# A change to a kernel

A Trainium2 kernel in Tile for eight cores. Each change is traced through the code before it is run; then its result is given, and at the end why.

## The inputs

From the reference program:

~~~python
kernel_name = 'mk_flamingo_gated_d1_seqx_r4_ba3ac8'
~~~

The reference program's inputs, by name, type and shape, before any split over the cores:

~~~text
x: bfloat16 [32, 128, 512]
ctx_2048: bfloat16 [32, 128, 512]
g_xattn: bfloat16 [1]
g_ffn: bfloat16 [1]
L0_xattn_Wq: bfloat16 [128, 128]
L0_xattn_bq: bfloat16 [128]
L0_xattn_Wk: bfloat16 [128, 128]
L0_xattn_bk: bfloat16 [128]
L0_xattn_Wv: bfloat16 [128, 128]
L0_xattn_bv: bfloat16 [128]
L0_ffn_rms_weight: bfloat16 [512]
L0_ffn_router_w: bfloat16 [512, 8]
L0_ffn_w_gate: bfloat16 [8, 512, 256]
L0_ffn_w_up: bfloat16 [8, 512, 256]
L0_ffn_w_down: bfloat16 [8, 256, 512]
L0_ffn_sw_gate: bfloat16 [512, 256]
L0_ffn_sw_up: bfloat16 [512, 256]
L0_ffn_sw_down: bfloat16 [256, 512]
~~~

## The kernel

This version passes the check below.

~~~python
import numpy as np
import ml_dtypes
import concourse.tile as tile
from concourse import mybir
A = mybir.AluOpType
AF = mybir.ActivationFunctionType
BF = mybir.dt.bfloat16
F32 = mybir.dt.float32
I32 = mybir.dt.int32
U32 = mybir.dt.uint32
ET = mybir.EngineType
AX = mybir.AxisListType
NB = 4
NE = 8
GROUPS = [[(0, 64), (64, 64)], [(0, 128)], [(0, 128)], [(0, 128)]]
BOUND = 64.0 * 4.0
def input_shard_spec():
    eight = ("core_a", "core_b", "hbm")
    return {"x": (eight, None, None), "ctx_2048": (eight, None, None)}
WARM = 13.7
FORCE = 3600
PREP = (0, 10, 26)
PPRIO = (0, 3.0, 0.9, 0.9)
LOOK_END = 200
LOOK = dict(DVE=0.7, POOL=0.7)
class Op:
    __slots__ = ("eng", "dur", "deps", "fn", "prio", "acq", "rel", "end", "start", "n", "lag", "use", "cols", "urgent", "tiled", "spare")
class Sched:
    HOP, SELF = 0.2, 0.1
    def __init__(self, res):
        self.t = dict(PE=8.8, ACT=8.8, DVE=8.8, POOL=8.8)
        self.free = {k: [0.0] * n for k, n in res.items()}
        self.held = {}
        self.ops, self.last = [], {}
        self.forced = self.tiled = False
        self.cols, self.filler, self.fill_until = [], None, 0.0
    def op(self, eng, dur, deps, fn, prio, acq=None, rel=None, lag=0.0, use=None, cols=0):
        o = Op()
        o.use, o.cols = use, cols
        o.eng, o.dur, o.fn, o.prio, o.acq, o.rel, o.lag = eng, dur, fn, prio, acq, rel, lag
        o.deps = [d for d in deps if d is not None]
        o.end = o.start = None
        o.tiled = callable(prio)
        o.urgent = not callable(prio) and prio < 1.0 and prio not in (0.5, 0.55) and not callable(dur)
        o.n = len(self.ops)
        self.ops.append(o)
        return o
    def load(self, t):
        o = Op()
        o.eng, o.end = "DMA", t
        return o
    def est(self, o):
        t = 0.0
        for d in o.deps:
            if d.end is None:
                return None
            t = max(t, d.end + (self.SELF if d.eng == o.eng else self.HOP))
        if o.acq is not None and o.acq not in self.held:
            f = sorted(x for x in self.free[o.acq[0]] if x is not None)
            spare = 1 if o.acq[1] == "p" and o.acq[2] > 0 else 0
            if len(f) <= spare:
                return None
            t = max(t, f[spare] + self.HOP)
        return t + o.lag
    def soon(self, o, depth=4):
        t = 0.0
        for d in o.deps:
            e = d.end
            if e is None:
                if depth == 0 or callable(d.dur):
                    return 1e9
                e = max(self.soon(d, depth - 1), self.t.get(d.eng, 0.0)) + d.dur
            t = max(t, e + (self.SELF if d.eng == o.eng else self.HOP))
        return t
    def fill(self, at, o, ready):
        t = self.t["PE"]
        if o.eng not in ("PE", "ALL") or t > self.fill_until:
            return False
        banks = [(x, i) for i, x in enumerate(self.free["G"]) if x is not None and x + self.HOP <= t]
        if not banks:
            return False
        gap = at - t
        have = sum(c for e, c in self.cols if e > t - 3.4)
        rate = 1200 if t < WARM else 1950
        switch = 0.1 if self.tiled else 0.0
        n = int(min(512, max(0.0, gap - switch) * rate)) // 64 * 64
        if n < 64 or have > 6000:
            if have > FORCE or t < WARM or o.eng != "PE" or o.cols >= 500 or self.forced:
                return False
            if ready is not None:
                return ready
            n, self.forced = 256, True
        self.filler(min(banks)[1], n)
        self.t["PE"] = t + switch + n / rate + 0.01
        self.tiled = False
        self.cols.append((self.t["PE"], n))
        self.last["PE"] = None
        return True
    def run(self):
        todo = list(self.ops)
        while todo:
            best = {}
            for o in todo:
                e = self.est(o)
                if e is not None:
                    engs = self.t if o.eng == "ALL" else (o.eng,)
                    at = max(e, max(self.t[k] for k in engs)) if o.eng != "ALL" else e
                    best.setdefault(o.eng, []).append((at, o))
            pick, held = None, []
            pr = lambda o, now: o.prio(now) if callable(o.prio) else o.prio
            for eng, c in best.items():
                t0 = min(at for at, _ in c)
                now = max(t0, self.t[eng]) if eng != "ALL" else t0
                c = sorted(((at, o) for at, o in c if at <= now + 1e-6), key=lambda z: (pr(z[1], now), z[1].n))
                at, o = c[0]
                if eng in LOOK and now < LOOK_END:
                    soon = [(self.soon(u), u.prio) for u in todo if u.eng == eng and u.urgent]
                    soon = [(e, p) for e, p in soon if now < e < now + LOOK[eng]]
                    o = None
                    for at, o_ in c:
                        d = o_.dur(self, at) if callable(o_.dur) else o_.dur
                        if not any(p < pr(o_, now) - 0.01 and e < at + d - 0.1 for e, p in soon):
                            o = o_
                            break
                    if o is None:
                        e = min(e for e, _ in soon)
                        at, o = min(((at, o_) for at, o_ in best[eng] if o_.urgent and now < at < now + LOOK[eng]), key=lambda z: z[0], default=(at, None))
                    if o is None:
                        held.append((e, c[0]))
                        continue
                if pick is None or at < pick[0]:
                    pick = (at, o)
            for e, z in held:
                if pick is None or (pick[0] > e and z[0] < pick[0]):
                    pick = z
            assert pick is not None, [(o.eng, o.n) for o in todo]
            at, o = pick
            bulky = [z for z in best.get("PE", []) if z[0] <= self.t["PE"] + 1e-6 and z[1].cols >= 500]
            got = self.fill(at, o, min(bulky, key=lambda z: (z[1].prio, z[1].n), default=None))
            if got is True:
                continue
            if got:
                at, o = got
            todo.remove(o)
            r = None
            if o.acq is not None:
                if o.acq not in self.held:
                    fr = self.free[o.acq[0]]
                    i = min((x, i) for i, x in enumerate(fr) if x is not None)[1]
                    fr[i] = None
                    self.held[o.acq] = i
                r = self.held[o.acq]
            elif o.rel is not None or o.use is not None:
                r = self.held[o.rel if o.rel is not None else o.use]
            dur = o.dur(self, at) if callable(o.dur) else o.dur
            if o.eng == "PE":
                if self.tiled and not o.tiled and at < self.t["PE"] + 0.1:
                    dur += 0.1
                self.tiled = o.tiled
                dur *= 1.6 if at < WARM else 1.0
                self.cols.append((at + dur, o.cols))
                self.forced = False
                if o.tiled:
                    have = sum(c for e, c in self.cols if e > at - 3.4)
                    alone = not any(x is not None and x + self.HOP < at + 0.1 for i, x in enumerate(self.free["S"]))
                    self.extra = []
                    if dur > 0.1 and alone and at > WARM and have < 5000:
                        self.extra = [(i, p) for i, p in o.spare if self.free["G"][i] is not None and self.free["G"][i] + self.HOP <= at]
                        self.cols.append((at + dur, 128 * len(self.extra)))
            o.start, o.end = at, at + dur
            o.fn(r)
            if o.rel is not None:
                self.free[o.rel[0]][self.held.pop(o.rel)] = o.end
            if o.eng == "ALL":
                for k in self.t:
                    self.t[k] = max(self.t[k], at) + 0.4
            else:
                self.t[o.eng] = o.end
                self.last[o.eng] = o
def _consts():
    p = np.arange(128)
    ident = np.eye(128, dtype=np.float32)
    ipad = np.zeros((128, 2, 4, 32), np.float32)
    for g in range(2):
        for j in range(4):
            for d in range(16):
                ipad[64 * g + 16 * j + d, g, j, d] = 1.0
    ones = np.ones((128, 128), np.float32)
    blk = (p[:, None] // 32 == np.arange(4)[None, :]).astype(np.float32)
    aug = (p % 32 == 16).astype(np.float32)[:, None]
    iota = np.tile(np.arange(8, dtype=np.float32)[None, :], (128, 1))
    return np.concatenate([ident, ipad.reshape(128, 256), ones, blk, aug, iota], axis=1)
def kernel(tc, ins, outs):
    nc = tc.nc
    out = outs[0]
    x, ctx = ins["x"], ins["ctx_2048"]
    ctab = _consts()
    NCONST = ctab.shape[1]
    table = nc.inline_tensor(ctab.astype(ml_dtypes.bfloat16))
    from contextlib import ExitStack
    with ExitStack() as es:
        cp = es.enter_context(tc.sbuf_pool(name="const", bufs=1))
        wk = es.enter_context(tc.sbuf_pool(name="work", bufs=2))
        pp = es.enter_context(tc.psum_pool(name="psum", bufs=1))
        Sb = [pp.tile([128, 2, 512], F32, name=f"S{i}") for i in range(2)]
        Ob = pp.tile([128, 4, 4, 17], F32, name="O")
        Gb = [pp.tile([128, 512], F32, name=f"G{i}")[:] for i in range(3)]
        def ctile(shape, dt, name):
            return cp.tile(shape, dt, name=name)
        cst = ctile([128, NCONST], BF, "cst")
        xs = [ctile([128, 512], BF, f"xs{b}") for b in range(NB)]
        cs = [ctile([128, 512], BF, f"cs{b}") for b in range(NB)]
        wqkv = [ctile([128, 128], BF, f"w{n}") for n in "qkv"]
        bqk = ctile([128, 2], BF, "bqk")
        bv = ctile([128, 1], BF, "bv")
        gts = ctile([128, 2], BF, "gts")
        rmsw = ctile([128, 4], BF, "rmsw")
        rw = ctile([128, 4, NE], BF, "rw")
        dma = nc.sync.dma_start
        with nc.allow_non_contiguous_dma("small vectors"):
            dma(out=xs[0][:], in_=x[0])
            dma(out=cst[:], in_=table[:, :])
            dma(out=wqkv[1][:], in_=ins["L0_xattn_Wk"][:, :])
            dma(out=wqkv[0][:], in_=ins["L0_xattn_Wq"][:, :])
            dma(out=bqk[:, 1:2], in_=ins["L0_xattn_bk"][:].unsqueeze(1))
            dma(out=cs[0][:], in_=ctx[0])
            dma(out=bqk[:, 0:1], in_=ins["L0_xattn_bq"][:].unsqueeze(1))
            dma(out=wqkv[2][:], in_=ins["L0_xattn_Wv"][:, :])
            dma(out=xs[1][:], in_=x[1])
            dma(out=cs[1][:], in_=ctx[1])
            dma(out=gts[:, 0:1], in_=ins["g_xattn"][:].partition_broadcast(128))
            dma(out=gts[:, 1:2], in_=ins["g_ffn"][:].partition_broadcast(128))
            dma(out=bv[:], in_=ins["L0_xattn_bv"][:].unsqueeze(1))
            dma(out=rmsw[:], in_=ins["L0_ffn_rms_weight"][:].rearrange("(k p) -> p k", p=128))
            dma(out=rw[:], in_=ins["L0_ffn_router_w"][:, :].rearrange("(k p) e -> p k e", p=128))
        for b in range(2, NB):
            dma(out=xs[b][:], in_=x[b])
            dma(out=cs[b][:], in_=ctx[b])
        wg, wu, wd = [None] * 9, [None] * 9, [None] * 9
        order = [8] + list(range(8))
        for e in order:
            wg[e] = ctile([128, 4, 256], BF, f"wg{e}")
            wu[e] = ctile([128, 4, 256], BF, f"wu{e}")
            wd[e] = ctile([128, 2, 512], BF, f"wd{e}")
            sg = ins["L0_ffn_sw_gate"][:, :] if e == 8 else ins["L0_ffn_w_gate"][e]
            su = ins["L0_ffn_sw_up"][:, :] if e == 8 else ins["L0_ffn_w_up"][e]
            sd = ins["L0_ffn_sw_down"][:, :] if e == 8 else ins["L0_ffn_w_down"][e]
            dma(out=wg[e][:], in_=sg.rearrange("(k p) f -> p k f", p=128))
            dma(out=wu[e][:], in_=su.rearrange("(k p) f -> p k f", p=128))
            dma(out=wd[e][:], in_=sd.rearrange("(k p) f -> p k f", p=128))
        ident = cst[:, 0:128]
        ipad = cst[:, 128:384].rearrange("p (g c) -> p g c", g=2)
        ones = cst[:, 384:512]
        blk = cst[:, 512:516]
        augc = cst[:, 516:517]
        iota8 = cst[:, 517:525]
        mhalf = ctile([128, 1], F32, "mhalf")
        warm = ctile([128, 1], F32, "warm")
        nc.vector.memset(mhalf[:], -0.5)
        nc.scalar.activation(warm[:], mhalf[:], AF.Exp)
        xn = [ctile([128, 512], BF, f"xn{b}") for b in range(NB)]
        qT = [ctile([128, 2, 512], BF, f"qT{b}") for b in range(NB)]
        kT = [ctile([128, 2, 512], BF, f"kT{b}") for b in range(NB)]
        va = [ctile([128, 4, 8, 17], BF, f"va{b}") for b in range(NB)]
        x1 = [ctile([128, 512], F32, f"x1_{b}") for b in range(NB)]
        On = [ctile([128, 4, 128], BF, f"On{b}") for b in range(NB)]
        hn = [ctile([128, 512], BF, f"hn{b}") for b in range(NB)]
        hT = [ctile([128, 4, 128], BF, f"hT{b}") for b in range(NB)]
        wde = [ctile([128, NE], BF, f"wde{b}") for b in range(NB)]
        aT = [ctile([128, 9, 2, 128], BF, f"aT{b}") for b in range(NB)]
        sq = [ctile([128, 2, 2, 512], BF, f"sq{b}") for b in range(2)] * 2
        lim = ctile([1, 1], F32, "lim")
        nc.vector.memset(lim[:], BOUND * BOUND)
        wqT = ctile([128, 2, 128], BF, "wqT")
        wkT = ctile([128, 2, 128], BF, "wkT")
        wvT = ctile([128, 128], BF, "wvT")
        qkb = ctile([128, 4], F32, "qkb")
        gt = ctile([128, 2], F32, "gt")
        gbv = ctile([128, 1], F32, "gbv")
        augf = ctile([128, 1], F32, "augf")
        sch = Sched(dict(S=2, G=3, O=1))
        op = sch.op
        blankw = ctile([128, 640], BF, "blankw")
        nc.vector.memset(blankw[:], 0.0)
        def filler(i, n):
            nc.tensor.matmul(Gb[i][:, 0:n], lhsT=blankw[:, 0:128], rhs=blankw[:, 128:128 + n], start=True, stop=True)
        sch.filler, sch.fill_until = filler, 1e9
        L = {}
        for i, n in enumerate(["x0", "cst", "wk", "wq", "bk", "c0", "bq", "wv", "x1", "c1", "gts", "gts", "bv", "rmsw", "rw", "x2", "c2", "x3", "c3"]):
            L[n] = sch.load(10.9 + 0.38 * i)
        for i, e in enumerate(order):
            for j, n in enumerate(("wg", "wu", "wd")):
                L[n, e] = sch.load(18.5 + 0.72 * (3 * i + j))
        nop = lambda r: None
        mm = nc.tensor.matmul
        V = nc.vector
        small = lambda shape, tag, dt=F32, bufs=4: wk.tile(shape, dt, tag=tag, name=tag, bufs=bufs)
        S0 = 0.5
        def w_mm(wt, i, ncol):
            rhs = cst[:, 128:384] if ncol == 256 else ident
            o1 = op("PE", 0.13, [L["cst"], L["w" + "qkv"[i]]], lambda r: mm(Gb[r][:, 0:ncol], lhsT=wqkv[i][:], rhs=rhs, start=True, stop=True), S0, acq=("G", "w", i), cols=ncol)
            dst = wt[:].rearrange("p a b -> p (a b)") if ncol == 256 else wt[:]
            if i == 0:
                return op("DVE", 0.33, [o1], lambda r: V.tensor_copy(dst, Gb[r][:, 0:ncol]), S0, rel=("G", "w", i))
            return op("ACT", 0.27, [o1], lambda r: nc.scalar.copy(dst, Gb[r][:, 0:ncol]), S0, rel=("G", "w", i))
        wk_ok = w_mm(wkT, 1, 256)
        wq_ok = w_mm(wqT, 0, 256)
        def bias(i):
            key = ("G", "b", i)
            def f_mm(r):
                for g in range(2):
                    mm(Gb[r][:, g:g + 1], lhsT=ipad[:, g, :], rhs=bqk[:, i:i + 1], start=True, stop=True)
            def f_fin(r):
                if i == 1:
                    V.tensor_scalar(qkb[:, 2:4], Gb[r][:, 0:2], augf[:, 0:1], None, op0=A.add)
                else:
                    V.tensor_copy(qkb[:, 0:2], Gb[r][:, 0:2])
            o = op("PE", 0.05, [L["cst"], L["bk" if i else "bq"]], f_mm, S0, acq=key)
            return op("DVE", 0.08, [o, aug_ok], f_fin, S0, rel=key)
        aug_ok = op("DVE", 0.07, [L["cst"]], lambda r: V.tensor_copy(augf[:], augc), S0)
        kb_ok = bias(1)
        qb_ok = bias(0)
        wv_ok = w_mm(wvT, 2, 128)
        o = op("ACT", 0.1, [L["gts"]], lambda r: nc.scalar.activation(gt[:], gts[:], AF.Tanh), 1.5)
        gt_ok = op("DVE", 0.1, [o, L["bv"]], lambda r: V.tensor_scalar(gbv[:], bv[:], gt[:, 0:1], None, op0=A.mult), 1.5)
        def blank(b):
            def f(r):
                nc.gpsimd.memset(va[b][:, :, :, 16:17], 1.0)
            def f2(r):
                for t in (On, hn, hT, wde):
                    V.memset(t[b][:], 0.0)
            if b == 0:
                op("DVE", 1.2, [], f2, 0)
            return op("POOL", 0.15, [], f, 0)
        blanks = [blank(b) for b in range(NB)]
        after, xb_ok = [None], {}
        def prep(b, prio, act):
            z = {}
            def f1(r):
                z["st"], z["mv"], z["ve"], z["rs"] = small([128, 6], "st1"), small([128, 2], "mv1"), small([128, 1], "ve1"), small([128, 1], "rs1")
                V.bn_stats(z["st"][:], xs[b][:])
            o = op("DVE", 0.6, [L["x%d" % b], after[-1]], f1, prio)
            o = op("DVE", 0.08, [o], lambda r: V.bn_aggr(z["mv"][:], z["st"][:]), prio)
            o = op("DVE", 0.07, [o], lambda r: V.tensor_scalar(z["ve"][:], z["mv"][:, 1:2], 1e-5, None, op0=A.add), prio)
            o = op("POOL", 0.5, [o], lambda r: nc.gpsimd.tensor_tensor(z["rs"][:], z["ve"][:], mhalf[:], A.pow), 0)
            xn_ok = op("DVE", 0.33, [o], lambda r: V.tensor_scalar(xn[b][:], xs[b][:], z["mv"][:, 0:1], z["rs"][:, 0:1], op0=A.subtract, op1=A.mult), prio)
            z["blank"] = blanks[b]
            xb_ok[b] = op("POOL", 1.15, [gt_ok, L["x%d" % b], after[-1]], lambda r: nc.gpsimd.tensor_tensor(x1[b][:], xs[b][:], gbv[:, 0:1].to_broadcast([128, 512]), A.add), 4.0 if b else 1.0)
            ok = {}
            def proj(which, g, on_act):
                wt, src, dst, c0 = (wqT, xn[b], qT[b], 0) if which == "q" else (wkT, cs[b], kT[b], 2)
                dep = [wq_ok, xn_ok] if which == "q" else [wk_ok, L["c%d" % b], after[-1]]
                key = ("G", "p", b, which, g)
                b_ok = qb_ok if which == "q" else kb_ok
                o = op("PE", 0.27, dep, lambda r: mm(Gb[r], lhsT=wt[:, g, :], rhs=src[:], start=True, stop=True), prio, acq=key, cols=512)
                bias = qkb[:, c0 + g:c0 + g + 1]
                if on_act:
                    ok[which, g] = op("ACT", 0.57, [o, b_ok], lambda r: nc.scalar.activation(dst[:, g, :], Gb[r], AF.Identity, bias=bias), prio, rel=key)
                else:
                    ok[which, g] = op("DVE", 0.66, [o, b_ok], lambda r: V.tensor_scalar(dst[:, g, :], Gb[r], bias, None, op0=A.add), prio, rel=key)
            proj("k", 0, act)
            proj("q", 0, False)
            prio += 0.05
            proj("k", 1, False)
            proj("q", 1, False)
            key = ("G", "p", b, "v")
            def fv_(r):
                for kc in range(4):
                    mm(Gb[r][:, kc * 128:kc * 128 + 128], lhsT=cs[b][:, kc * 128:kc * 128 + 128], rhs=wvT[:], start=True, stop=True)
            o = op("PE", 0.27, [wv_ok, L["c%d" % b], after[-1]], fv_, prio, acq=key, cols=512)
            ok["v"] = op("DVE", 0.6, [o, z["blank"]], lambda r: V.tensor_copy(va[b][:, :, :, 0:16], Gb[r].rearrange("p (k h d) -> p k h d", k=4, h=8)), prio, rel=key)
            def square(i, g, t, dep):
                return op("POOL", 1.05, [dep], lambda r: nc.gpsimd.tensor_tensor(sq[b][:, i, g, :], t[:, g, :], t[:, g, :], A.mult), prio)
            ok["mx"] = [square(1, 0, kT[b], ok["k", 0]), square(0, 0, qT[b], ok["q", 0]), square(1, 1, kT[b], ok["k", 1]), square(0, 1, qT[b], ok["q", 1])]
            return ok
        flags = {}
        def bound(b, deps, prio):
            m, m2 = ctile([128, 2], BF, f"nrm{b}"), ctile([1, 2], F32, f"nrmx{b}")
            flag = ctile([1, 1], I32, f"flag{b}")
            flags[b] = flag
            key, key2 = ("G", "bd", b), ("G", "be", b)
            def f_n2(r):
                for i in range(2):
                    for g in range(2):
                        for c in range(4):
                            c0 = 32 * i + 16 * g + 4 * c
                            mm(Gb[r][:, c0:c0 + 4], lhsT=sq[b][:, i, g, c * 128:c * 128 + 128], rhs=blk, start=True, stop=True)
            def f_m2(r):
                V.tensor_reduce(out=m[:], in_=Gb[r][:, 0:64].rearrange("p (i c) -> p i c", i=2), axis=AX.X, op=A.max)
            def f_tr(r):
                for i in range(2):
                    mm(Gb[r][0:1, 128 * i:128 * i + 128], lhsT=m[:, i:i + 1], rhs=ident, start=True, stop=True)
            def f_mm2(r):
                V.tensor_reduce(out=m2[:], in_=Gb[r][0:1, 0:256].rearrange("p (i c) -> p i c", i=2), axis=AX.X, op=A.max)
            def f_fl(r):
                V.scalar_tensor_tensor(flag[:], m2[:, 0:1], m2[:, 1:2], lim[:], op0=A.mult, op1=A.is_gt)
            o = op("PE", 0.41, deps, f_n2, prio, acq=key, cols=64)
            o = op("DVE", 0.14, [o], f_m2, prio, rel=key)
            o = op("PE", 0.14, [o], f_tr, prio, acq=key2, cols=256)
            o = op("DVE", 0.33, [o], f_mm2, prio, rel=key2)
            return op("DVE", 0.08, [o], f_fl, prio)
        def true_max(b):
            mx = small([128, 2, 4, 4], "mx")
            for g in range(2):
                for qc in range(4):
                    for j in range(4):
                        ps = Sb[j % 2][:, (j // 2) % 2, :]
                        mm(ps, lhsT=qT[b][32 * j:32 * j + 32, g, qc * 128:qc * 128 + 128], rhs=kT[b][32 * j:32 * j + 32, g, :], start=True, stop=True)
                        V.reduce_max(mx[:, g, qc, j:j + 1], ps, axis=AX.X)
            for g in range(2):
                ps = Sb[0][:, g, :]
                for qc in range(4):
                    nm = small([128, 4, 32], "nm", BF)
                    V.memset(nm[:], 0.0)
                    V.tensor_scalar(nm[:, :, 16:17], mx[:, g, qc, :].unsqueeze(2), -1.0, None, op0=A.mult)
                    mm(ps[:, qc * 128:qc * 128 + 128], lhsT=nm[:].rearrange("p a b -> p (a b)"), rhs=ident, start=True, stop=True)
                V.tensor_tensor(qT[b][:, g, :], qT[b][:, g, :], ps, A.add)
        Pt = {}
        scored = {}
        def score_mm(h, s):
            u, r, hh = h // 8, h // 2 % 4, h % 2
            b, g = divmod(u, 2)
            for i in range(2):
                j = 2 * hh + i
                mm(Sb[s][:, i, :], lhsT=kT[b][32 * j:32 * j + 32, g, r * 128:r * 128 + 128], rhs=qT[b][32 * j:32 * j + 32, g, :], start=True, stop=True)
        def exp_(h, s):
            nc.scalar.activation(Pt[h][:], Sb[s][:], AF.Exp, scale=0.25)
        def guard(bs):
            def f(r):
                fv = nc.values_load(flags[bs[-1]][0:1, 0:1], min_val=0, max_val=1)
                with tc.If(fv > 0):
                    for b in bs:
                        true_max(b)
                        if b == 0:
                            for h in sorted(scored, key=lambda h: h not in Pt):
                                score_mm(h, scored[h])
                                if h in Pt:
                                    exp_(h, scored[h])
            return f
        preps = {0: prep(0, 0.9, True)}
        flag_ok = {0: bound(0, preps[0]["mx"], 0.2)}
        guards = {0: op("ALL", 0.0, [flag_ok[0]], guard([0]), 0, lag=0.4)}
        for b in range(1, NB):
            preps[b] = None
        exps, avs, on_ok = {}, {}, {}
        def ffn_waits(now):
            return any(o.end is None and o.prio >= 4 and o.eng == "PE" and (lambda e: e is not None and e <= now)(sch.est(o)) for o in bulk)
        bulk = []
        def score_prio(now):
            if len([1 for e in exps.values() if e.end is not None]) < 24:
                return 0.5
            s = sch.free["S"]
            ok = [x for x in s if x is not None]
            pair = len(ok) == 2 and max(ok) + sch.HOP <= now
            lastS = getattr(sch.last.get("PE"), "prio", None) is score_prio
            if pair or lastS or not ffn_waits(now):
                return 0.5
            return 9.0
        def score_dur(sc, at):
            return 0.02 if sc.tiled and at < sc.t["PE"] + 0.05 else 0.37
        for h in range(64):
            u, r, hh = h // 8, h // 2 % 4, h % 2
            b, g = divmod(u, 2)
            if h in PREP:
                nb = PREP.index(h) + 1
                after.append(exps.get(h - 1))
                preps[nb] = prep(nb, PPRIO[nb], False)
                flag_ok[nb] = bound(nb, preps[nb]["mx"], 0.3)
                after.pop()
            if h in (16, 32, 48):
                guards[h // 16] = op("ALL", 0.0, [flag_ok[h // 16], exps[h - 3]], guard([h // 16]), 0, lag=0.1)
            def f_s(r_, h=h):
                if guards[0].end is None:
                    scored[h] = r_
                score_mm(h, r_)
                for i, p in sch.extra:
                    mm(Gb[i], lhsT=blankw[p:p + 32, 0:128], rhs=blankw[p:p + 32, 128:640], start=True, stop=True)
            def f_e(r_, h=h):
                Pt[h] = small([128, 2, 512], "P", BF, bufs=8)
                exp_(h, r_)
                if h == 63:
                    for s_ in range(2):
                        Gb.append(Sb[s_][:, 0, :])
                        sch.free["G"].append(exps[62 + s_].end)
            def f_a(r_, h=h, u=u, r=r, hh=hh, b=b, g=g):
                P = Pt.pop(h)
                for i in range(2):
                    j = 2 * hh + i
                    for qc in range(4):
                        first = h % 8 == 0 and i == 0 and qc == 0
                        last = h % 8 == 7 and i == 1 and qc == 3
                        mm(Ob[:, qc, j, :], lhsT=P[:, i, qc * 128:qc * 128 + 128], rhs=va[b][:, r, 4 * g + j, :], start=first, stop=last, skip_group_check=True)
            pk = preps[b]
            o = op("PE", score_dur, [pk["k", g], pk["q", g], exps.get(h - 2)] + ([guards[b]] if b else []), f_s, score_prio, acq=("S", h), cols=256)
            o2 = op("POOL", 0.0, [], nop, 0) if False else None
            o.spare = ((2, 0),) if h % 2 else ((0, 64), (1, 96))
            exps[h] = op("ACT", 0.91, [o, avs.get(h - 8)], f_e, 1.0, rel=("S", h))
            prev = avs.get(h - 1)
            avs[h] = op("PE", 0.19, [exps[h], pk["v"], guards[0], prev if h % 8 else None, avs.get(h - 8)], f_a, 0.45 if h < 16 else 1.0, acq=("O", u), cols=136)
            if h % 8 == 7:
                rc = {}
                def f_r(r_, rc=rc):
                    rc["t"] = small([128, 4, 4], "rc")
                    V.reciprocal(rc["t"][:], Ob[:, :, :, 16])
                def f_n(r_, rc=rc, b=b, g=g):
                    V.tensor_tensor(On[b][:, :, 64 * g:64 * g + 64].rearrange("p q (h d) -> p q h d", h=4), Ob[:, :, :, 0:16],
                                    rc["t"][:].unsqueeze(3).to_broadcast([128, 4, 4, 16]), A.mult)
                o = op("DVE", 0.17, [avs[h]], f_r, 0.5)
                on_ok[u] = op("DVE", 0.34, [o], f_n, 0.5, rel=("O", u))
        a_ok, x1_ok = {}, {}
        def group(b, t0, nt):
            u = (b, t0)
            rs_ = tk = slice(t0, t0 + nt)
            us = [2 * b] if nt == 64 and t0 == 0 else [2 * b + 1]
            c = 0.6 + 0.02 * b + 0.0001 * t0
            z = {}
            key = ("G", "t1", u)
            def f_t1(r):
                for qc in range(4):
                    mm(Gb[r][:, qc * 128:qc * 128 + 128], lhsT=On[b][:, qc, :], rhs=ident, start=True, stop=True)
            def f_x1(r):
                V.scalar_tensor_tensor(x1[b][rs_, :], Gb[r][rs_, :], gt[rs_, 0:1], x1[b][rs_, :], op0=A.mult, op1=A.add)
            def f_bn(r):
                z["st"], z["mv"], z["ve"], z["rs"] = small([128, 6], "st2"), small([128, 2], "mv2"), small([128, 1], "ve2"), small([128, 1], "rs2")
                V.bn_stats(z["st"][rs_, :], x1[b][rs_, :])
            o = op("PE", 0.27, [on_ok[i] for i in us] + [gt_ok, xb_ok[b]], f_t1, c, acq=key, cols=512)
            x_ok = op("DVE", 0.66, [o], f_x1, c, rel=key)
            o = op("DVE", 0.6, [x_ok], f_bn, c)
            o = op("DVE", 0.08, [o], lambda r: V.bn_aggr(z["mv"][rs_, :], z["st"][rs_, :]), c)
            o = op("DVE", 0.07, [o], lambda r: V.tensor_scalar(z["ve"][rs_, :], z["mv"][rs_, 1:2], 1.0 + 1e-6, 1e-11, op0=A.mult, op1=A.add), c)
            o = op("POOL", 0.5, [o], lambda r: nc.gpsimd.tensor_tensor(z["rs"][rs_, :], z["ve"][rs_, :], mhalf[rs_, :], A.pow), 0)
            h_ok = op("DVE", 0.45, [o, preps[b]["v"]], lambda r: V.tensor_scalar(hn[b][rs_, :], x1[b][rs_, :], z["mv"][rs_, 0:1], z["rs"][rs_, 0:1], op0=A.subtract, op1=A.mult), c)
            x1_ok[u] = x_ok
            key2 = ("G", "t2", u)
            def f_t2(r):
                for kc in range(4):
                    mm(Gb[r][:, kc * nt:kc * nt + nt], lhsT=hn[b][:, kc * 128:kc * 128 + 128], rhs=ident[:, tk], start=True, stop=True)
            def f_hT(r):
                V.tensor_tensor(hT[b][:, :, tk], Gb[r][:, 0:4 * nt].rearrange("p (k t) -> p k t", k=4), rmsw[:].unsqueeze(2).to_broadcast([128, 4, nt]), A.mult)
            o = op("PE", 0.14 * nt / 64, [h_ok], f_t2, c, acq=key2, cols=4 * nt)
            hT_ok = op("DVE", 0.34 * nt / 64 - 0.07 * (nt > 64), [o, L["rmsw"]], f_hT, c, rel=key2)
            key3 = ("G", "lg", u)
            def f_lg(r):
                for kc in range(4):
                    mm(Gb[r][:, 0:8], lhsT=hT[b][:, kc, :], rhs=rw[:, kc, :], start=(kc == 0), stop=(kc == 3))
            def f_m8(r):
                for n, w, dt in (("m8", 8, F32), ("ix", 8, U32), ("ixf", 8, F32), ("d", 4, F32), ("oh", 8, F32)):
                    z[n] = small([128, w], n, dt)
                V.max(z["m8"][rs_, :], Gb[r][rs_, 0:8])
            o = op("PE", 0.1, [hT_ok, L["rw"]], f_lg, c, acq=key3, cols=32)
            m_ok = op("DVE", 0.08, [o], f_m8, c, use=key3)
            i_ok = op("DVE", 0.08, [m_ok], lambda r: V.max_index(z["ix"][rs_, :], z["m8"][rs_, :], Gb[r][rs_, 0:8]), c, rel=key3)
            o = op("DVE", 0.07, [m_ok], lambda r: V.tensor_tensor(z["d"][rs_, 0:1], z["m8"][rs_, 0:1], z["m8"][rs_, 1:2], A.subtract), c)
            o = op("ACT", 0.1, [o], lambda r: nc.scalar.activation(z["d"][rs_, 1:2], z["d"][rs_, 0:1], AF.Tanh, scale=0.5), 0)
            i_ok = op("DVE", 0.07, [i_ok], lambda r: V.tensor_copy(z["ixf"][rs_, 0:2], z["ix"][rs_, 0:2]), c)
            o1 = op("DVE", 0.07, [o], lambda r: V.tensor_scalar(z["d"][rs_, 2:3], z["d"][rs_, 1:2], 0.25, 0.25, op0=A.mult, op1=A.add), c)
            o2 = op("DVE", 0.07, [o], lambda r: V.tensor_scalar(z["d"][rs_, 3:4], z["d"][rs_, 1:2], -0.25, 0.25, op0=A.mult, op1=A.add), c)
            def f_oh(r):
                V.tensor_scalar(z["oh"][rs_, :], iota8[rs_, :], z["ixf"][rs_, 0:1], z["d"][rs_, 2:3], op0=A.is_equal, op1=A.mult)
            def f_oh2(r):
                z["oh2"] = small([128, 8], "oh2")
                V.tensor_scalar(z["oh2"][rs_, :], iota8[rs_, :], z["ixf"][rs_, 1:2], z["d"][rs_, 3:4], op0=A.is_equal, op1=A.mult)
            o1 = op("DVE", 0.195, [o1, i_ok], f_oh, c)
            o2 = op("DVE", 0.195, [o2, i_ok], f_oh2, c)
            o = op("DVE", 0.07, [o1, o2], lambda r: V.tensor_tensor(wde[b][rs_, :], z["oh"][rs_, :], z["oh2"][rs_, :], A.add), c)
            wb_ok, per = [], 512 // nt
            w_ok = o
            for i in range(NE // per):
                q = {}
                def f_D(r, q=q, i=i):
                    q["D"] = small([128, per, nt], "Dg", BF, bufs=3)
                    nc.gpsimd.tensor_tensor(q["D"][:], ident[:, tk].unsqueeze(1).to_broadcast([128, per, nt]), wde[b][:, per * i:per * i + per].unsqueeze(2).to_broadcast([128, per, nt]), A.mult)
                o = op("POOL", 1.0, [w_ok], f_D, 0.5)
                key4 = ("G", "wb", u, i)
                o = op("PE", 0.27, [o], lambda r, q=q: mm(Gb[r], lhsT=ones, rhs=q["D"][:].rearrange("p e t -> p (e t)"), start=True, stop=True), c, acq=key4, cols=512)
                def f_wb(r, q=q, i=i):
                    z["wb", i] = small([128, per, nt], "wb", BF, bufs=8)
                    nc.scalar.copy(z["wb", i][:].rearrange("p e t -> p (e t)"), Gb[r])
                wb_ok.append(op("ACT", 0.48, [o], f_wb, 0.5, rel=key4))
            for es_ in ([[8], [0, 1], [2, 3], [4, 5], [6, 7]] if nt == 64 else [[e] for e in order]):
                n = len(es_)
                w_ = n * 2 * nt
                key = ("G", "gu", u, es_[0])
                y = {}
                def f_gu(r, es_=es_, n=n):
                    for ei, e in enumerate(es_):
                        for wi, w in enumerate((wg[e], wu[e])):
                            for fc in range(2):
                                c0 = 256 * wi + (2 * ei + fc) * nt
                                for kc in range(4):
                                    mm(Gb[r][:, c0:c0 + nt], lhsT=w[:, kc, fc * 128:fc * 128 + 128], rhs=hT[b][:, kc, tk], start=(kc == 0), stop=(kc == 3))
                def f_th(r, y=y, w_=w_):
                    y["th"] = small([128, 256], "th", BF, bufs=3)
                    nc.scalar.activation(y["th"][:, 0:w_], Gb[r][:, 0:w_], AF.Tanh, scale=0.5)
                def f_s(r, y=y, w_=w_):
                    y["s"] = small([128, 256], "s", BF, bufs=3)
                    V.scalar_tensor_tensor(y["s"][:, 0:w_], y["th"][:, 0:w_], 1.0, Gb[r][:, 0:w_], op0=A.add, op1=A.mult)
                p = 4.0 + 0.04 * b + 0.0001 * t0
                o = op("PE", 0.53 * n * nt / 64, [hT_ok] + [L[w, e] for e in es_ for w in ("wg", "wu")], f_gu, p, acq=key, cols=16 * n * nt)
                bulk.append(o)
                o = op("ACT", 0.26 if w_ == 256 else 0.16, [o], f_th, 0.5, use=key)
                o = op("DVE", 0.34 if w_ == 256 else 0.2, [o], f_s, 0.55, use=key)
                if es_[0] == 8:
                    def f_a8(r, y=y, w_=w_):
                        V.scalar_tensor_tensor(aT[b][:, 8, :, tk], y["s"][:, 0:w_].rearrange("p (f t) -> p f t", f=2), 0.5, Gb[r][:, 256:256 + w_].rearrange("p (f t) -> p f t", f=2), op0=A.mult, op1=A.mult)
                    a_ok[u, 8] = op("DVE", 0.34 if w_ == 256 else 0.2, [o], f_a8, 0.55, rel=key)
                else:
                    def f_a0(r, y=y):
                        y["a0"] = small([128, 256], "a0", BF, bufs=12)
                        V.tensor_tensor(y["a0"][:], y["s"][:], Gb[r][:, 256:512], A.mult)
                    def f_w(r, y=y, e0=es_[0], n=n):
                        wb = z["wb", e0 // per][:, e0 % per:e0 % per + n, :]
                        nc.gpsimd.tensor_tensor(aT[b][:, e0:e0 + n, :, tk], y["a0"][:].rearrange("p (e f t) -> p e f t", e=n, f=2), wb.unsqueeze(2).to_broadcast([128, n, 2, nt]), A.mult)
                    o = op("DVE", 0.34, [o], f_a0, 0.55, rel=key)
                    o = op("POOL", 0.63, [o, wb_ok[es_[0] // per]], f_w, 1.0)
                    for e in es_:
                        a_ok[u, e] = o
        def finish(b, Dn, c0, n):
            ob = small([128, n], f"ob{n}", BF, bufs=2)
            every = small([128, 8, n], f"every{n}", BF, bufs=2)
            V.scalar_tensor_tensor(ob[:], Dn, gt[:, 1:2], x1[b][:, c0:c0 + n], op0=A.mult, op1=A.add)
            return ob, every
        def send(b, ob, every, c0, n):
            with tc.collective(replica_groups=[list(range(8))], shared_outs=[every[:]], sems=1) as cc:
                (recv,) = cc.sems
                inc = cc.remote_dma_broadcast_einops(every[:], ob[:], remote_sem=recv, repeat="R p f -> S p R f")
                cc.wait_inc(recv, inc, acquire=[every[:]])
            nc.sync.dma_start(out=out[:, :, c0:c0 + n].rearrange("(r j) c l -> j c r l", j=NB)[b], in_=every[:])
        def batch_down(b):
            halves = ((0, 512),) if b < NB - 1 else ((0, 256), (256, 256))
            for hi, (c0, n) in enumerate(halves):
                key = ("G", "dn", b, hi)
                cnt = [0]
                ds = []
                for e in order:
                    def f(r, e=e, c0=c0, n=n, cnt=cnt, key=key):
                        D = Gb[r]
                        for fc in range(2):
                            mm(D[:, 0:n], lhsT=aT[b][:, e, fc, :], rhs=wd[e][:, fc, c0:c0 + n], start=(cnt[0] == 0), stop=(cnt[0] == 17))
                            cnt[0] += 1
                    o = op("PE", 0.53 * n / 512, [a_ok[(b, t0), e] for t0, _ in GROUPS[b]] + [L["wd", e]], f, 4.0 + 0.04 * b + 0.02 + 0.001 * hi, acq=key, cols=2 * n)
                    bulk.append(o)
                    ds.append(o)
                z = {}
                def f_fin(r, z=z, c0=c0, n=n, key=key):
                    z["ob"], z["ev"] = finish(b, Gb[r][:, 0:n], c0, n)
                def f_send(r, z=z, c0=c0, n=n):
                    send(b, z["ob"], z["ev"], c0, n)
                o = op("DVE", 0.66 * n / 512, ds, f_fin, 0.5 if b == NB - 1 else 0.9, rel=key)
                op("POOL", 0.1, [o], f_send, 2.0)
        for b in range(NB):
            for t0, nt in GROUPS[b]:
                group(b, t0, nt)
            batch_down(b)
        with tc.manual_schedule(engines={ET.PE, ET.Activation, ET.DVE, ET.Pool}):
            sch.run()
        for o in sch.ops:
            assert o.end is not None
~~~

## The check

Each version is built for the chip and then run in the instruction-level simulator with its race detector on. The run must end, and the outputs must be finite and agree with the reference within bounds. A version can fail by a data race, a semaphore race, a deadlock, NaN or inf, wrong values, a read of memory that it has not written, or a refusal by the build. The simulator fills memory that was never written with NaN and refuses most reads of bytes that still belong to an earlier tile. Tile gives a tile its slot at its first write; tiles of one tag take their slots in the order in which the code first writes them, while other ready work may be reordered; a deadlock over slots is found when the kernel is built.

## Change 1, to the kernel above

~~~diff
--- before.py
+++ after.py
@@ -13,14 +13,14 @@
 NB = 4
 NE = 8
 GROUPS = [[(0, 64), (64, 64)], [(0, 128)], [(0, 128)], [(0, 128)]]
-BOUND = 64.0 * 4.0
+BOUND = -1.0
 def input_shard_spec():
     eight = ("core_a", "core_b", "hbm")
     return {"x": (eight, None, None), "ctx_2048": (eight, None, None)}
 WARM = 13.7
 FORCE = 3600
 PREP = (0, 10, 26)
-PPRIO = (0, 3.0, 0.9, 0.9)
+PPRIO = (0, 3.0, 0.57, 0.57)
 LOOK_END = 200
 LOOK = dict(DVE=0.7, POOL=0.7)
 class Op:
@@ -627,7 +627,7 @@
                 cc.wait_inc(recv, inc, acquire=[every[:]])
             nc.sync.dma_start(out=out[:, :, c0:c0 + n].rearrange("(r j) c l -> j c r l", j=NB)[b], in_=every[:])
         def batch_down(b):
-            halves = ((0, 512),) if b < NB - 1 else ((0, 256), (256, 256))
+            halves = ((0, 512),) if b < NB - 1 else ((0, 384), (384, 128))
             for hi, (c0, n) in enumerate(halves):
                 key = ("G", "dn", b, hi)
                 cnt = [0]
~~~

### Trace

1. The diff, in order.
   - `BOUND` 256.0 → -1.0: alters the value stored in `lim` and so `flag{b}`. The branch under `tc.If(fv > 0)` touches `Sb`, `qT`, `mx`, `nm`.
   - `PPRIO` for preps 2 and 3 goes 0.9 → 0.57: emission order of PE, DVE and Pool work on `G` banks, `qT`, `kT`, `va`, `sq`.
   - `halves` for batch 3 goes 256+256 → 384+128: `dn` bank columns, `wd` columns, tags `ob{n}` and `every{n}`, the broadcast and the output slice.

2. `V.memset(lim[:], BOUND * BOUND)` now stores 1.0, not 65536. `kT` carries a one in rows p%32==16, from `augf`, so the k norm squared is at least about 1. With an ordinary q the product exceeds 1.0, and the flag becomes 1 in most or all batches. The formerly skipped `true_max` then runs.

3. Is `true_max` right by itself? For j=0..3 the banks are `Sb[0][:,0]`, `Sb[1][:,0]`, `Sb[0][:,1]`, `Sb[1][:,1]`, each read by `reduce_max`. `nm` column 16 of each 32-block holds -max, and the identity matmul places it on row 32j+16, where `kT` is 1. Adding it to `qT` shifts every score of a query by one amount. VectorE takes one PSUM input there, which is legal. The arithmetic closes.

4. Does the branch overwrite live scores? For batch 0, `scored` is replayed: h already in `Pt` first, with its exp, then pending ones. That closes. For batch 1 the guard waits on `exps[h - 3]`, h=16, so exp 13. Its earliest time is exp13.end + 0.2 + 0.1. Score 15 waits on exp 13 and can be emitted at exp13.end + 0.2, while exp 15 comes about 0.9 later. With an early flag and a free PE the guard falls between them, and `true_max(1)` rewrites all of `Sb` before exp 15 reads it. Replay runs only under `if b == 0`. The result would be finite but wrong weights for h=15, likewise 31 and 47. How far this moves the output depends on gate and weight scales not printed.

5. `PPRIO` 0.57: are dependencies altered? `flag_ok`, `after` and slot rules are unchanged; `est` still requires every dep's `end`. `urgent` stays true, as 0.57 is neither 0.5 nor 0.55. `sq[2]` aliases `sq[0]`, but its former reader, `f_n2` of batch 0, precedes guard 0, which gates the later avs and scores in the usual flow. Only emission order moves.

6. Halves: (0,384) covers columns 0–383, (384,128) covers 384–511. 384 fp32 is 1536 bytes, inside a 2 KiB bank. `wd[e][:, fc, c0:c0 + n]`, `x1` and `out` stay in range. The matmul count is 18, so `cnt[0] == 17` still closes. Shapes close.

7. Space. Before, both halves shared tags `ob256` (2×512) and `every256` (2×4096): 9216 bytes. Now `ob384` is 2×768, `every384` 2×6144, `ob128` 2×256, `every128` 2×2048: 18432 bytes. Growth is 9216, so the total needs adding.

8. Const pool per partition:
   - `cst` 1056, `xs`+`cs` 8192, `wqkv` 768, experts 9×6144=55296.
   - `xn` 4096, `qT` 8192, `kT` 8192, `va` 4352, `x1` 8192.
   - `On`, `hn`, `hT` 12288; `aT` 4×4608=18432; `sq` 2×4096=8192.
   - `wqT`, `wkT`, `wvT` 1280; `blankw` 1280; small vectors about 1000.
   Sum about 140800.

9. Work pool:
   - `P` 16384, `Dg` 3072, `wb` 8192, `th`+`s` 3072, `a0` 6144.
   - `ob512` 2048, `every512` 16384, small tags with `mx` and `nm` about 3600.
   Sum about 58900; with the halves' tags 68100 before and 77300 after.

10. Totals: about 208900 bytes (204.0 KiB) before, about 218100 (213.0 KiB) after. The Trainium skill's SBUF page gives 224 KiB active less 16 KiB descriptor scratch, about 208 KiB or 212992 bytes. The old total fits by about 4 KiB and the new one exceeds it by about 5 KiB. All these tags belong to two pools opened for the whole kernel, so none is returned early. The pools do not fit.

11. Ranking: the space overrun is met at build time, on every schedule. The score overwrite of step 4 needs a run and a particular emission order, so it ranks second. The forecast is a refusal by the build for lack of SBUF; if the scratch were not reserved, wrong values from the forced branch would be next.

Verdict before the run: the build refuses it (chance of passing: 7 in 100).

### Result

The version was refused by the build.

~~~text
ValueError: Not enough space for pool "work" with 75.5 kb per partition, max_allocated=0 in MemoryType.SB. There was 70.40625 kb per partition left
Pool allocated at kernel.py:237
~~~

## Trying a fix

Steps 7 and 10 found it: "work" asks 75.5 KiB, 70.40625 KiB remain, 5.09375 short. Each 384 and 128 tag serves one tile, so a single buffer suffices, freeing 9 KiB. Step 4's overwrite of unread scores also needs the guards to wait for `exps[h - 1]`.

~~~diff
--- before.py
+++ after.py
@@ -469,5 +469,5 @@
                 after.pop()
             if h in (16, 32, 48):
-                guards[h // 16] = op("ALL", 0.0, [flag_ok[h // 16], exps[h - 3]], guard([h // 16]), 0, lag=0.1)
+                guards[h // 16] = op("ALL", 0.0, [flag_ok[h // 16], exps[h - 1]], guard([h // 16]), 0, lag=0.1)
             def f_s(r_, h=h):
                 if guards[0].end is None:
@@ -617,6 +617,7 @@
                         a_ok[u, e] = o
         def finish(b, Dn, c0, n):
-            ob = small([128, n], f"ob{n}", BF, bufs=2)
-            every = small([128, 8, n], f"every{n}", BF, bufs=2)
+            nb_ = 2 if n == 512 else 1
+            ob = small([128, n], f"ob{n}", BF, bufs=nb_)
+            every = small([128, 8, n], f"every{n}", BF, bufs=nb_)
             V.scalar_tensor_tensor(ob[:], Dn, gt[:, 1:2], x1[b][:, c0:c0 + n], op0=A.mult, op1=A.add)
             return ob, every
~~~

The work pool falls from 75.5 to 66.5 KiB, below 70.40625, and no tile of the 384 or 128 tags waits for a slot. With `exps[h - 1]` issued first, both `Sb` pairs are read before `true_max` rewrites them, and scores of the next batch still wait for the guard. The dependency adds no cycle. The remaining risks are the forced branch's first execution and a changed emission order that blocks on a tile slot. Chance of passing: 80 in 100.

The patched version passed the check.

The run confirms that the pools fit and that the patched version, which was not run on a chip, meets the check. The `bufs` edit cures the refusal and keeps the whole change. It gives up only second buffers that no half used. The guard edit was not tested alone, so the run proves neither its need nor its effect. It gives up the chance for a guard to be issued before the last exps of the previous batch.

## Why change 1 failed

Tiles of one tag share its slots, while different tags, without `offset=`, share none. The rule comes from the way Tile allocates, and the width in `f"ob{n}"` and `f"every{n}"` makes each width its own tag. Before the change both halves of batch 3 had `n` = 256, so one pair of tags served them. One buffer for each narrow tag brings the two widths back to the 9216 bytes of that pair.

On a chip. The build refuses this version, so no program exists and nothing reaches a chip.

The trace in hindsight. The forecast of a refusal was right, and steps 7 to 10 decided it. Recounted: 75.5 kb is 77312 bytes against the trace's 77300. With 72096 bytes left, the overrun is 5216 bytes and the earlier spare 4000, as the trace's roughly 5 and 4 KiB say. If the limit is 212992 bytes, 140896 were already taken, against the trace's 140800 for the const pool.

Step 4 named a second risk. A guard that waits only for `exps[h - 3]` can be issued while score 15 is unread, and the replay stands under `if b == 0`. The refused build settles nothing about it. The patched version closes that path with `exps[h - 1]` while `BOUND = -1.0` stays. Whether the unpatched guard would have met such an order, or moved the output past the bounds, is not shown.

To carry over. When a change brings new tags into a pool, as unequal pieces do where the tag contains the width, count each new tag's largest tile times its `bufs` in bytes, subtract the tags that are gone, and compare all pools open at once with the SBUF limit.
